# A change to a kernel

A Trainium2 kernel in raw Bass. Each change is traced through the code before it is run; then its result is given, and at the end why.

## The inputs

From the reference program:

~~~python
kernel_name = 'mk_seq_postln_d2_jaxref_r8_37ae21'
~~~

The reference program's inputs, by name, type and shape:

~~~text
L0_attn_x: float32 [4, 1024, 128]
L0_attn_t: float32 [512, 128]
L0_ffn_w_shared_in: float32 [128, 256]
L0_ffn_w_shared_out: float32 [128, 128]
L0_ffn_w1_shared: float32 [128, 256]
L0_ffn_w2: float32 [8, 128, 128]
L0_ffn_w_gate: float32 [128, 8]
L0_ffn_gate_bias: float32 [8]
L1_attn_phazor: float32 [128, 2]
L1_attn_phazor_init: float32 [128, 2]
L1_attn_last_conv_re: float32 [128]
L1_attn_last_conv_im: float32 [128]
L1_ffn_w_shared_in: float32 [128, 256]
L1_ffn_w_shared_out: float32 [128, 128]
L1_ffn_w1_shared: float32 [128, 256]
L1_ffn_w2: float32 [8, 128, 128]
L1_ffn_w_gate: float32 [128, 8]
L1_ffn_gate_bias: float32 [8]
~~~

## The kernel

This version passes the check below. Parts that the changes do not touch are left out, as marked.

~~~python
import itertools
import numpy as np
import concourse.bass as bass
from concourse import mybir
from contextlib import ExitStack
F32 = mybir.dt.float32
ALU = mybir.AluOpType
ACT = mybir.ActivationFunctionType
AX = mybir.AxisListType
ADD, SUB, MUL = ALU.add, ALU.subtract, ALU.mult
P = 128
BATCH, TIME = 4, 1024
TAPS = 512
CHUNKS = TIME // P
WIDE = BATCH * P
HALF = WIDE // 2
GROUP = 512
TILES = GROUP // P
EXPERTS = 8
HALF_EXPERTS = EXPERTS // 2
EPS = 1e-5
# ... lines 22 to 25 left out
ROOT_P = float(1.0 / np.sqrt(P))
GROUPS = 2 * BATCH
UNITS = 2 * GROUPS
ROUTES = 2 * BATCH
NT = 2 * TILES
LAST = UNITS - 1
PARTS = 2
PART_AT = [0, TILES - 1, TILES]
LOGITS = NT * EXPERTS
STRIP = 32
STRIPS = P // STRIP
STRIP_TOKENS = NT * P // STRIPS
DOUBLINGS = 10
# ... lines 39 to 69 left out
FWD_PARTS = [(0, 4), (4, 8), (8, LOADED)]
FWD_SLOT = {3: (0, 1, 1, 14), 1: (2, 3, 3, 15), 5: (4, 5, 5, 16), 2: (6, 17, 7, 18), 4: (8, 19, 9, 20), 0: (10, 11, 12, 13)}
INV_SLOT = {3: (0, 1, 14, 0), 1: (2, 3, 3, 15), 5: (4, 5, 5, 16), 2: (6, 7, 17, 18), 4: (8, 9, 19, 20), 0: (10, 11, 12, 13)}
# ... lines 73 to 81 left out
def constants():
    return {
# ... lines 84 to 86 left out
        "rank": np.tile(np.arange(EXPERTS, 0, -1, dtype=np.float32), (P, 1, 1)),
# ... lines 88 to 94 left out
ROUTES_OF = [(0, 1), (2,), (3,), (4,), (5,), (6,), (7,)]
# ... lines 96 to 99 left out
X_ORDER = [0, 2, 6, 4, 1, 5, 7, 3]
X_PARTS = [(0, 4), (4, 7), (7, 8)]
# ... lines 102 to 105 left out
SUMMED = [2, 4]
# ... lines 107 to 138 left out
def build(nc, d, out):
    ctx = ExitStack()
    with ctx:
        def sb(name, shape, dt=F32):
            return ctx.enter_context(nc.sbuf_tensor(name, shape, dt))
        def sem(name):
            return ctx.enter_context(nc.semaphore(name))
        xy = sb("xy", [P, 2, CHUNKS, HALF])
        def y_at(batch, first, count):
            return xy[:, batch // 2, first:first + count, batch % 2 * P:(batch % 2 + 1) * P]
        def y_chunk(batch, chunk):
            return xy[:, batch // 2, chunk, batch % 2 * P:(batch % 2 + 1) * P]
        def home(n, first=0, count=TILES):
            return y_at(n % GROUPS // 2, n % 2 * TILES + first, count)
# ... lines 153 to 157 left out
        def tile_at(half, at, other=None):
# ... lines 159 to 162 left out
        FWD_AT = {name: 12 + i for i, name in enumerate((
            "Fm", "Em", "Fp", "Ep", "s15", "d15", "d06", "d24", "H", "B", "F", "G", "E", "D", "A", "C", "x3"))}
        INV_AT = {name: at for at, name in zip([*range(12, 28), *range(30, 40)], (
# ... lines 166 to 176 left out
        wbc = [first[:, i * 4096:(i + 1) * 4096].rearrange("p (e c) -> p e c", e=EXPERTS) for i in range(2)]
# ... lines 178 to 188 left out
        UNITY = {1.0: ident[:], -1.0: filt[:, 0], 0.5: filt[:, 1], -0.5: filt[:, 2]}
# ... lines 190 to 196 left out
        xT = [sb(f"xT{k}", [P, GROUP]) for k in range(GROUPS)]
        shifted, expo, key, pick = (sb(n, [P, 2 * NT, EXPERTS]) for n in ("shifted", "expo", "key", "pick"))
        gate = sb("gate", [P, 4, EXPERTS, TILES])
        gateT = [sb(f"gateT{i}", [4 * EXPERTS * TILES, P]) for i in range(2)]
        peak, total, rtotal, top, peak2, top2 = (sb(n, [P, 2 * NT]) for n in ("peak", "total", "rtotal", "top", "peak2", "top2"))
        junk = [xT[4 + e // 3][:, e % 3 * P:(e % 3 + 1) * P] for e in range(1 + EXPERTS)]
        ssq, ve, rs = ([sb(f"{n}{i}", [P, TILES]) for i in range(2)] for n in ("ssq", "ve", "rs"))
        nm3, ssq3, ve3, rs3, sh3 = ([sb(f"{n}{i}", [P, TILES]) for i in range(2)]
# ... lines 205 to 209 left out
        half_neg, half_pos = sb("half_neg", [P, NT]), sb("half_pos", [P, 1])
# ... lines 211 to 217 left out
        factor = [xT[GROUPS - 2][:], xT[GROUPS - 1][:]]
        def table_tmp(j):
            return xT[4][:, 0:1 << j], xT[5][:, 0:1 << j]
        ps = [ctx.enter_context(nc.psum_tensor(f"ps{i}", [P, GROUP], F32)) for i in range(8)]
        def block_bank(half, kind, i):
            return ps[BANKS[half][TURNS[half].index((kind, i))]]
        t_ps = [ps[4], ps[5]]
# ... lines 225 to 230 stand in the diff
        r_turned = [ps[2][:, 0:2 * P] if r == 1 else route_ps[:, 2 * P:4 * P] for r in range(ROUTES)]
        def r_logit(r):
            return r_turned[r].rearrange("p (h j s) -> p j h s", h=2, j=STRIPS)[:, :, :, 0:EXPERTS]
        r_key, r_rest = route_ps[:, 0:2 * LOGITS], route_ps[:, 2 * LOGITS:4 * LOGITS]
        r_gateT = route_ps[:, 4 * LOGITS:4 * LOGITS + P]
        gates = nc.dram_tensor("gates", (ROUTES, 2 * EXPERTS * TILES, P), F32).ap()
        x_loaded = [[sem(f"x_loaded{h}_{n}") for n in range(len(X_PARTS))] for h in range(2)]
        t_loaded, param_loaded = sem("t_loaded"), sem("param_loaded")
        fwd_loaded = [sem(f"fwd_loaded{i}") for i in range(3)]
        fwd_made, inv_made = sem("fwd_made"), sem("inv_made")
        inv_loaded, const_loaded = sem("inv_loaded"), sem("const_loaded")
        weights_loaded = [sem(f"weights_loaded{l}") for l in range(2)]
        set_up, padded, rows_set = sem("set_up"), sem("padded"), sem("rows_set")
        tab_sums, factored = sem("tab_sums"), sem("factored")
        dve_t, fwd_step = sem("dve_t"), [sem(f"fwd_step{h}") for h in range(2)]
        unity_made, sums_done, sums_kept = sem("unity_made"), sem("sums_done"), sem("sums_kept")
        t_block, x_block, t_kept = sem("t_block"), sem("x_block"), sem("t_kept")
        products, spectra, z_block, z_kept = sem("products"), sem("spectra"), sem("z_block"), sem("z_kept")
        dve_inv, pool_inv = [sem(f"dve_inv{h}") for h in range(2)], sem("pool_inv")
        inv_scaled = sem("inv_scaled")
        pool_col, pool_tab, act_tab = sem("pool_col"), sem("pool_tab"), sem("act_tab")
        dve_ln1, pool_ln1 = sem("dve_ln1"), sem("pool_ln1")
        normed1 = [sem(f"normed1_{k}") for k in range(GROUPS)]
        mean_found, centred = sem("mean_found"), sem("centred")
        ch_ready, ch_copied = sem("ch_ready"), sem("ch_copied")
        logits_done, logits_kept, logits_turned = sem("logits_done"), sem("logits_kept"), sem("logits_turned")
# ... lines 257 to 268 stand in the diff
        def load_x(engine, half, part):
            lo, hi = X_PARTS[part]
            target = xy[:, half, lo:hi].rearrange("p n c -> p (n c)")
            if part == 2:
                target = tile_at(half, FWD_AT["x3"])
            first_ = P * HALF * (half * CHUNKS + lo)
            source = d["L0_attn_x"][first_:first_ + P * HALF * (hi - lo)].rearrange("(p c) -> p c", p=P)
            engine.dma_start(target, source).then_inc(x_loaded[half][part], 16)
        def load_fwd(engine, part):
            lo, hi = FWD_PARTS[part]
            source = d["fwd"][P * P * lo:P * P * hi].rearrange("(p n c) -> p n c", p=P, c=P)
            engine.dma_start(fwd[:, lo:hi], source).then_inc(fwd_loaded[part], 16)
# ... lines 281 to 289 left out
        def _(sp):
            sp.dma_start(t_in, d["L0_attn_t"]).then_inc(t_loaded, 16)
            load_fwd(sp, 0)
            for part in range(len(X_PARTS)):
                load_x(sp, 0, part)
            load_fwd(sp, 1)
            load_fwd(sp, 2)
            sp.dma_start(inv[:, 0:LOADED], d["inv"]).then_inc(inv_loaded, 16)
            for part in range(len(X_PARTS)):
                load_x(sp, 1, part)
            sp.dma_start(ident[:], d["ident"]).then_inc(const_loaded, 16)
            sp.dma_start(rank[:], d["rank"]).then_inc(const_loaded, 16)
            for l in range(2):
                name = f"L{l}_ffn_"
                sp.dma_start(w_sin[l][:], d[name + "w_shared_in"]).then_inc(weights_loaded[l], 16)
                sp.dma_start(w_rin[l][:], d[name + "w1_shared"]).then_inc(weights_loaded[l], 16)
                sp.dma_start(w_out[l][:, 0], d[name + "w_shared_out"]).then_inc(weights_loaded[l], 16)
                sp.dma_start(w_out[l][:, 1:], d[name + "w2"].rearrange("e h c -> h e c")).then_inc(weights_loaded[l], 16)
                sp.wait_ge(padded, 4)
                sp.dma_start(w_gate[l][:, 0:EXPERTS], d[name + "w_gate"]).then_inc(weights_loaded[l], 16)
                for j in range(STRIPS):
                    sp.dma_start(bias[l][STRIP * j:STRIP * j + EXPERTS],
                                 d[name + "gate_bias"].rearrange("(p o) -> p o", o=1)).then_inc(weights_loaded[l], 16)
            def write_gates(r):
                sp.wait_ge(gate_copied, r + 1)
# ... lines 315 to 326 stand in the diff
                    sp.wait_ge(gate_written[ROUTE_OF[r] % 2], 16 * (ROUTE_OF[r] // 2 + 1))
                if n >= 2:
                    sp.wait_ge(scaled, EXPERTS * (n - 2) + HALF_EXPERTS)
                spread_part(n, r, g, 0)
                if n >= 2:
                    sp.wait_ge(scaled, EXPERTS * (n - 1))
                spread_part(n, r, g, 1)
            def store(n):
                sp.wait_ge(normed, n + 1)
                b, g = (n - GROUPS) // 2, n % 2
                sp.dma_start(out_dram[:, b, g], home(n)).then_inc(stored, 16)
# ... lines 338 to 341 left out
            for n in range(UNITS):
                if n - 1 in ROUTE_SLOT:
                    write_gates(ROUTE_SLOT[n - 1])
                written = 2 * sum(k < n for k in ROUTE_SLOT) + 4
                while spread < min(n + 4, written):
                    spread_gates(spread)
                    spread += 1
                if n - 1 >= GROUPS:
                    store(n - 1)
            sp.wait_ge(normed, LAST + 1)
            sp.dma_start(out_dram[:, BATCH - 1, 1, 0:PART_AT[1]], home(LAST, 0, PART_AT[1])).then_inc(stored, 16)
            sp.wait_ge(stored, 16 * (GROUPS - 1 + PARTS))
        @block.tensor
        def _(pe):
            mm = nc.tensor.matmul
            def filter_block(i):
                k = ORDER[i]
                pe.wait_ge(dve_t, after(T_DVE, T_READY[k]))
                if i >= 2:
                    pe.wait_ge(t_kept, 2 * (i - 1))
                for o in range(2):
                    for q in range(2):
                        if k == 0:
                            last_ = mm(t_ps[i % 2][:, (2 * o + q) * P:(2 * o + q + 1) * P], fwd[:, FWD_SLOT[0][2 * q + o], :],
                                       t_u[:, 0, q, :], start=True, stop=True)
                        else:
                            last_ = mm(t_ps[i % 2][:, o * P:(o + 1) * P], fwd[:, FWD_SLOT[k][2 * o + q], :], t_u[:, k, q, :],
                                       start=(q == 0), stop=(q == 1))
                last_.then_inc(t_block, 1)
# ... lines 371 to 383 left out
            def transform_block(half, kind, i, between=None, pieces=1):
                k, turn = ORDER[i], TURNS[half].index((kind, i))
                bank_free(half, turn)
                if kind == "f":
# ... lines 388 to 391 left out
                    matrices, slots, source, done = fwd, FWD_SLOT[k], u[half][k], x_block
                else:
# ... lines 394 to 397 left out
                    matrices, slots, source, done = inv, INV_SLOT[k], spec[half][k], z_block
                for o in range(2):
                    target = block_bank(half, kind, i)[:, o * HALF:(o + 1) * HALF]
                    if k == 0 and kind == "f":
                        last_ = mm(target, matrices[:, slots[2 * o], :], source[o], start=True, stop=True)
                        continue
                    for piece, q in itertools.product(range(pieces), range(2)):
                        at = slice(piece * HALF // pieces, (piece + 1) * HALF // pieces)
                        rows = prod[i % 2][q][:, o * HALF:(o + 1) * HALF] if k == 0 else source[q]
                        last_ = mm(target[:, at], matrices[:, slots[2 * o + q], :], rows[:, at], start=(q == 0), stop=(q == 1))
                    if o == 0 and between:
                        between()
                last_.then_inc(done, 1)
            def add_rows(k, between=None):
                for o, terms in enumerate(ROW_SUMS[k]):
                    for n, (name, factor_) in enumerate(terms):
                        rows = xy[:, 1, X_ORDER.index(7)] if name == "x7" else tile_at(1, FWD_AT[name])
                        last_ = mm(ps[SUMMED.index(k)][:, o * HALF:(o + 1) * HALF], UNITY[factor_], rows,
# ... lines 416 to 418 left out
                last_.then_inc(sums_done, 1)
            def channels(norm, k):
# ... lines 421 to 423 left out
                elif norm == 2:
                    pe.wait_ge(normed, k + 1)
# ... lines 426 to 429 left out
                for t in range(TILES):
                    last_ = nc.tensor.transpose(to_ch[:, t * P:(t + 1) * P], home(k, t, 1).rearrange("p t c -> p (t c)"), ident[:])
                last_.then_inc(ch_ready, 1)
            def tokens3(m):
# ... lines 434 to 436 left out
                for t in range(TILES):
                    last_ = nc.tensor.transpose(to_tok3[:, t * P:(t + 1) * P], zT[m % 2][:, t * P:(t + 1) * P], ident[:])
                last_.then_inc(z_ready, 1)
            def logits(r):
# ... lines 441 to 446 left out
                for j in range(STRIPS):
                    x = xT[2 * (r % BATCH) + j // 2]
                    last_ = mm(r_strips[STRIP * j:STRIP * (j + 1)], w_gate[l][:],
                               x[:, j % 2 * STRIP_TOKENS:(j % 2 + 1) * STRIP_TOKENS], start=True, stop=True)
                last_.then_inc(logits_done, 1)
            def turn_logits(r):
# ... lines 453 to 455 left out
                for h in range(2):
                    last_ = nc.tensor.transpose(r_turned[r][:, h * P:(h + 1) * P], logit_rows[:, h * P:(h + 1) * P], ident[:])
                last_.then_inc(logits_turned, 1)
            def turn_gates(r):
                rows = len(ROUTES_OF[r]) * NT * EXPERTS
# ... lines 461 to 463 left out
            def project(n, target, weights):
                pieces = TILES if n == 0 else 1
                for piece in range(pieces):
                    at = slice(piece * GROUP // pieces, (piece + 1) * GROUP // pieces)
                    last_ = mm(target[:, at], weights, xT[n % GROUPS][:, at], start=True, stop=True)
# ... lines 469 to 487 left out
            def routed_gate(n):
                l, x = n // GROUPS, xT[n % GROUPS]
                pe.wait_ge(silu_done, 2 * n + 1)
                mm(gate_ps[:], w_rin[l][:, 0:P], x[:], start=True, stop=True).then_inc(gate_done, 1)
            def routed_up(n):
                l, x = n // GROUPS, xT[n % GROUPS]
# ... lines 494 to 505 left out
            def tile_rows(target, n, t):
                l, at = n // GROUPS, slice(t * P, (t + 1) * P)
                mm(target[:, at], h_shared[n % 2][:, at], w_out[l][:, 0], start=True, stop=False)
                for e in range(EXPERTS):
                    if t == 0:
                        pe.wait_ge(scaled, EXPERTS * n + e + 1)
                    last_ = mm(target[:, at], hs[(EXPERTS * n + e) % 16][:, at], w_out[l][:, 1 + e], start=False,
                               stop=(e == EXPERTS - 1))
                return last_
            def experts(n, between):
# ... lines 516 to 519 left out
                if n >= 2:
                    pe.wait_ge(normed, n - 1)
# ... lines 522 to 524 left out
                for t in range(TILES):
                    last_ = tile_rows(y_ps[n % 2], n, t)
                    if t == TILES - 1:
                        last_.then_inc(y_ready, 1)
                    for act_between in between.get(t, ()):
                        act_between()
            def last_experts():
                pe.wait_ge(normed, LAST - 1)
                pe.wait_ge(normed3, GROUPS)
                pe.wait_ge(h_done, 2 * LAST + 1)
                for part in range(PARTS):
                    for t in range(PART_AT[part], PART_AT[part + 1]):
                        last_ = tile_rows(last_y[part], LAST, t)
                    last_.then_inc(y_ready, 1)
            def slot(n):
                between = {t: [] for t in range(TILES)}
# ... lines 541 to 571 left out
                if n == LAST:
                    last_experts()
                else:
                    experts(n, between)
            def keep_running(count):
                for _ in range(count):
                    mm(to_ch[:, 0:P], idle_rows, idle_rows, start=True, stop=True)
            pe.wait_ge(rows_set, 1)
            keep_running(14)
            pe.wait_ge(fwd_made, 1)
# ... lines 582 to 589 stand in the diff
            transform_block(0, "f", 2)
            pe.wait_ge(fwd_made, 6)
            filter_block(4)
            filter_block(5)
            transform_block(0, "f", 3)
            transform_block(0, "f", 4)
            transform_block(0, "f", 5)
# ... lines 597 to 635 left out
        def _(act):
            run = nc.scalar.activation
            act.dma_start(params[:], d["params"]).then_inc(param_loaded, 16)
            def keep_filter(i):
                k = ORDER[i]
                act.wait_ge(t_block, i + 1)
                if k == 0:
                    run(t_spec[:, 0:4], t_ps[i % 2][:].rearrange("p (a c) -> p a c", a=4), ACT.Copy).then_inc(t_kept, 1)
                    return
                at = 3 * k + 1
                run(t_spec[:, at:at + 2], t_ps[i % 2][:, 0:2 * P].rearrange("p (a c) -> p a c", a=2), ACT.Copy).then_inc(t_kept, 1)
                run(t_spec[:, at + 2], t_ps[i % 2][:, 0:P], ACT.Copy).then_inc(t_kept, 1)
            def make_forward(part):
                act.wait_ge(fwd_loaded[part], 16)
                if part == 0:
                    run(fwd[:, 14:16], fwd[:, 0:3:2], ACT.Copy, scale=-1.0).then_inc(fwd_made, 1)
                if part == 1:
                    run(fwd[:, 16], fwd[:, 4], ACT.Copy, scale=-1.0).then_inc(fwd_made, 1)
                    run(fwd[:, 17], fwd[:, 7], ACT.Copy, scale=ROOT).then_inc(fwd_made, 1)
                    run(fwd[:, 18], fwd[:, 6], ACT.Copy, scale=-ROOT).then_inc(fwd_made, 1)
                if part == 2:
                    run(fwd[:, 19], fwd[:, 9], ACT.Copy, scale=ROOT).then_inc(fwd_made, 1)
                    run(fwd[:, 20], fwd[:, 8], ACT.Copy, scale=-ROOT).then_inc(fwd_made, 1)
            def make_inverse():
                act.wait_ge(inv_loaded, 16)
                run(inv[:, 14], inv[:, 1], ACT.Copy, scale=-1.0).then_inc(inv_made, 1)
                run(inv[:, 15:17], inv[:, 2:5:2], ACT.Copy, scale=-1.0).then_inc(inv_made, 1)
                run(inv[:, 17:20:2], inv[:, 7:10:2], ACT.Copy, scale=ROOT).then_inc(inv_made, 1)
                run(inv[:, 18:21:2], inv[:, 6:9:2], ACT.Copy, scale=-ROOT).then_inc(inv_made, 1)
            def keep_inverse(half, i):
                bank = block_bank(half, "i", i)
                act.wait_ge(z_block, 6 * half + i + 1)
                for o in range(2):
                    run(u[half][ORDER[i]][o], bank[:, o * HALF:(o + 1) * HALF], ACT.Copy).then_inc(z_kept, 1)
            def scale_differences():
                act.wait_ge(dve_inv[1], after(INV, "rm"))
                rows = tile_at(1, INV_AT["rm"], INV_AT["sm"])
                run(rows, rows, ACT.Copy, scale=ROOT).then_inc(inv_scaled, 1)
            def halve_sums():
                act.wait_ge(dve_inv[1], after(INV, "m"))
                run(tile_at(1, INV_AT["ph"], INV_AT["mh"]), tile_at(1, INV_AT["p"], INV_AT["m"]), ACT.Copy, scale=0.5).then_inc(
                    inv_scaled, 1)
            def keep_sums(k):
                n = SUMMED.index(k)
                act.wait_ge(sums_done, n + 1)
                run(tile_at(1, 2 * k, 2 * k + 1), ps[n][:].rearrange("p (i c) -> p i c", i=2), ACT.Copy).then_inc(sums_kept, 1)
            def centre_weights(l):
                act.wait_ge(weights_loaded[l], 16 * (5 + STRIPS))
                for e in range(1 + EXPERTS):
                    run(junk[e], w_out[l][:, e], ACT.Copy, scale=-1.0 / P, accum_out=w_mean[l][:, e:e + 1]).then_inc(mean_found, 1)
# ... lines 686 to 688 left out
            def normalise1(k):
                b, g = k // 2, k % 2
                act.wait_ge(pool_ln1, (ln1_piece(k) + 1) * 2)
                for t in range(TILES):
                    chunk = g * TILES + t
                    last_ = run(y_chunk(b, chunk), y_chunk(b, chunk), ACT.Identity,
                                bias=sh1[:, b, chunk:chunk + 1], scale=rs1[:, b, chunk:chunk + 1])
                last_.then_inc(normed1[k], 1)
            def copy_channels(norm, k):
                turn = CH_TURN[(norm, k)]
                act.wait_ge(ch_ready, turn + 1)
                if norm == 2:
                    if k >= 4:
                        act.wait_ge(driven, 2 * (k - 3))
                    target = x2T[k % 4]
                else:
# ... lines 705 to 708 left out
                    target = xT[k][:]
                run(target, to_ch[:], ACT.Copy).then_inc(ch_copied, 1)
# ... lines 711 to 720 left out
            def exponentials(r):
                count = len(ROUTES_OF[r])
                act.wait_ge(dve_gate, gate_steps(r) + 2 * count)
                run(expo[:, 0:count * NT], shifted[:, 0:count * NT], ACT.Exp).then_inc(exp_done, 1)
            def copy_gates(r):
# ... lines 726 to 728 left out
                rows = len(ROUTES_OF[r]) * NT * EXPERTS
                run(gateT[r % 2][0:rows], r_gateT[0:rows], ACT.Copy).then_inc(gate_copied, 1)
            def tile(n, t):
                return home(n, t, 1).rearrange("p t c -> p (t c)")
            def squares(n):
                act.wait_ge(summed, n + 1)
                if n >= 2:
                    act.wait_ge(pool_ve, n - 1)
                for t in range(TILES):
                    last_ = run(tile(n, t), y_ps[n % 2][:, t * P:(t + 1) * P], ACT.Square, scale=ROOT_P,
                                accum_out=ssq[n % 2][:, t:t + 1])
                last_.then_inc(squared, 1)
            def normalise(n):
                act.wait_ge(pool_rs, n + 1)
# ... lines 743 to 760 stand in the diff
                if m >= 2:
                    act.wait_ge(pool_rs3, 2 * (m - 1))
                for t in range(TILES):
                    run(tile(m, t), to_tok3[:, t * P:(t + 1) * P], ACT.Copy, scale=-1.0 / P,
                        accum_out=nm3[m % 2][:, t:t + 1]).then_inc(meant3, 1)
            def squares3(m):
                for t in range(TILES):
                    act.wait_ge(meant3, m * TILES + t + 1)
                    last_ = run(tile(m, t), to_tok3[:, t * P:(t + 1) * P], ACT.Square, bias=nm3[m % 2][:, t:t + 1],
                                accum_out=ssq3[m % 2][:, t:t + 1])
                last_.then_inc(squared3, 1)
            def normalise3(m):
                act.wait_ge(pool_rs3, 2 * (m + 1))
                for t in range(TILES):
                    last_ = run(tile(m, t), to_tok3[:, t * P:(t + 1) * P], ACT.Identity,
                                bias=sh3[m % 2][:, t:t + 1], scale=rs3[m % 2][:, t:t + 1])
                last_.then_inc(normed3, 1)
            def table_products(j):
# ... lines 779 to 782 left out
                run(cosT[:, n:2 * n], cosT[:, 0:n], ACT.Copy, scale=re).then_inc(act_tab, 1)
                run(tmp[0], sinT[:, 0:n], ACT.Copy, scale=im).then_inc(act_tab, 1)
                run(sinT[:, n:2 * n], sinT[:, 0:n], ACT.Copy, scale=re).then_inc(act_tab, 1)
                run(tmp[1], cosT[:, 0:n], ACT.Copy, scale=im).then_inc(act_tab, 1)
            def factor_products(half):
                at = slice(half * GROUP, (half + 1) * GROUP)
# ... lines 789 to 794 left out
                run(in_re[:, at], cosT[:, at], ACT.Copy, scale=phazor_init[:, 0:1]).then_inc(act_tab, 1)
                run(factor[0], sinT[:, at], ACT.Copy, scale=phazor_init[:, 1:2]).then_inc(act_tab, 1)
                run(in_im[:, at], cosT[:, at], ACT.Copy, scale=phazor_init[:, 1:2]).then_inc(act_tab, 1)
                run(factor[1], sinT[:, at], ACT.Copy, scale=phazor_init[:, 0:1]).then_inc(act_tab, 1)
# ... lines 799 to 863 left out
            for scale in (-1.0, 0.5, -0.5):
                run(UNITY[scale], ident[:], ACT.Copy, scale=scale).then_inc(unity_made, 1)
# ... lines 866 to 892 left out
            table_products(5)
            silu(1, 0)
            table_products(6)
            keep_inverse(1, 5)
            halve_sums()
            silu(1, 1)
            table_products(7)
# ... lines 900 to 910 stand in the diff
            tt, ts_ = nc.gpsimd.tensor_tensor, nc.gpsimd.tensor_scalar
            for l in range(2):
                nc.gpsimd.memset(w_gate[l][:], 0.0).then_inc(padded, 1)
                nc.gpsimd.memset(bias[l][:], 0.0).then_inc(padded, 1)
            nc.gpsimd.memset(half_neg[:], -0.5).then_inc(set_up, 1)
            nc.gpsimd.memset(eps[:], EPS).then_inc(set_up, 1)
            nc.gpsimd.memset(half_pos[:], 0.5).then_inc(set_up, 1)
            nc.gpsimd.memset(euler[:], float(np.e)).then_inc(set_up, 1)
# ... lines 919 to 921 left out
            def decay():
# ... lines 923 to 928 left out
                tt(col[:, 3:4], col[:, 2:3], half_pos[:, 0:1], ALU.pow).then_inc(pool_col, 1)
                tt(col[:, 4:5], col[:, 2:3], half_neg[:, 0:1], ALU.pow).then_inc(pool_col, 1)
                pool.wait_ge(pool_col, 4)
                ts_(powers[:, 0, 0:2], phazor, col[:, 4:5], None, MUL).then_inc(pool_col, 1)
                ts_(col[:, 5:6], col[:, 3:4], -1.0, None, MUL).then_inc(pool_col, 1)
                pool.wait_ge(pool_col, 6)
                tt(col[:, 6:7], euler[:, 0:1], col[:, 5:6], ALU.pow).then_inc(pool_col, 1)
                pool.wait_ge(pool_col, 7)
            def square_power(j):
# ... lines 938 to 941 left out
                ts_(powers[:, j + 1, 1:2], re, im, 2.0, MUL, MUL).then_inc(pool_tab, 1)
                pool.wait_ge(pool_tab, 2 + 4 * j + 3)
                tt(zr[:, j + 1:j + 2], powers[:, j, 2:3], powers[:, j, 3:4], SUB).then_inc(pool_tab, 1)
            def small_table(j):
                tmp = table_tmp(j)
                n, re, im = 1 << j, zr[:, j:j + 1], zi[:, j:j + 1]
                done = 2 + 4 * (DOUBLINGS - 1) + 6 * j
                pool.wait_ge(pool_tab, done)
                if j == 0:
                    pool.wait_ge(centred, 2 * (1 + EXPERTS))
                ts_(cosT[:, n:2 * n], cosT[:, 0:n], re, None, MUL).then_inc(pool_tab, 1)
                ts_(tmp[0], sinT[:, 0:n], im, None, MUL).then_inc(pool_tab, 1)
                ts_(sinT[:, n:2 * n], cosT[:, 0:n], im, None, MUL).then_inc(pool_tab, 1)
                ts_(tmp[1], sinT[:, 0:n], re, None, MUL).then_inc(pool_tab, 1)
                pool.wait_ge(pool_tab, done + 4)
# ... lines 957 to 963 left out
            def factor_sums(half):
                at = slice(half * GROUP, (half + 1) * GROUP)
# ... lines 966 to 1012 left out
            def scale_shift1(piece):
                b, first_, count = LN1_PIECES[piece]
                at = slice(first_, first_ + count)
                pool.wait_ge(dve_ln1, ln1_steps(piece + 1))
                tt(rs1[:, b, at], ve1[:, b, at], half_neg[:, 0:count], ALU.pow).then_inc(pool_ln1, 1)
                pool.wait_ge(pool_ln1, piece * 2 + 1)
                tt(sh1[:, b, at], nm1[:, b, at], rs1[:, b, at], MUL).then_inc(pool_ln1, 1)
            def root(n):
                pool.wait_ge(squared, n + 1)
                tt(ve[n % 2][:], ssq[n % 2][:], eps[:, 0:TILES], ADD).then_inc(pool_ve, 1)
                pool.wait_ge(pool_ve, n + 1)
# ... lines 1024 to 1037 stand in the diff
                pool.wait_ge(pool_ve3, m + 1)
                if m >= 2:
                    pool.wait_ge(normed3, m - 1)
                tt(rs3[m % 2][:], ve3[m % 2][:], half_neg[:, 0:TILES], ALU.pow).then_inc(pool_rs3, 1)
                pool.wait_ge(pool_rs3, 2 * m + 1)
                tt(sh3[m % 2][:], nm3[m % 2][:], rs3[m % 2][:], MUL).then_inc(pool_rs3, 1)
            def drive_state(m):
                lo, hi = m % 2 * GROUP, (m % 2 + 1) * GROUP
# ... lines 1046 to 1050 left out
                tt(drive[0][m % 2], x2T[m % 4], in_re[:, lo:hi], MUL).then_inc(driven, 1)
                tt(drive[1][m % 2], x2T[m % 4], in_im[:, lo:hi], MUL).then_inc(driven, 1)
            def turn_state(m):
                lo, hi = m % 2 * GROUP, (m % 2 + 1) * GROUP
                pool.wait_ge(scanned, 2 * m + 2)
                tt(drive[0][m % 2], state[0][:, lo:hi], cosT[:, lo:hi], MUL).then_inc(turned, 1)
                tt(drive[1][m % 2], state[1][:, lo:hi], sinT[:, lo:hi], MUL).then_inc(turned, 1)
# ... lines 1058 to 1103 left out
            for j in range(3, 7):
                table_sums(j)
            inverse_sums(2)
            table_sums(7)
            inverse_sums(3)
            table_sums(8)
            inverse_sums(4)
# ... lines 1111 to 1118 stand in the diff
            def filter_sums(piece):
                t = t_in
                A, C, Em, Ep = (t_w[:, i, :] for i in range(4))
                U = t_u
                t0, t1, t2, t3 = (t[:, T_ORDER.index(n), :] for n in range(4))
                if piece == 0:
                    dve.wait_ge(t_loaded, 16)
                    ts_(t0[0:1, :], t0[0:1, :], 1.0, None, ADD).then_inc(dve_t, 1)
# ... lines 1127 to 1129 left out
                if piece == 1:
                    stt(A, t2, 0.5, t0, MUL, ADD).then_inc(dve_t, 1)
                    stt(C, t1, 0.5, t3, MUL, ADD).then_inc(dve_t, 1)
                    dve.wait_ge(dve_t, after(T_DVE, "C"))
                    stt(U[:, 1], t[:, 1:4:2], ROOT, t_w[:, 0:2], MUL, ADD).then_inc(dve_t, 1)
                    stt(U[:, 5], t[:, 1:4:2], -ROOT, t_w[:, 0:2], MUL, ADD).then_inc(dve_t, 1)
                if piece == 2:
# ... lines 1137 to 1139 left out
                    stt(U[:, 2, 0, :], U[:, 4, 1, :], 0.5, Em, MUL, ADD).then_inc(dve_t, 1)
                    stt(U[:, 4, 0, :], U[:, 2, 1, :], -0.5, Ep, MUL, ADD).then_inc(dve_t, 1)
                    tt(U[:, 0, 0, :], Ep, U[:, 2, 1, :], ADD).then_inc(dve_t, 1)
                    tt(U[:, 0, 1, :], Em, U[:, 4, 1, :], SUB).then_inc(dve_t, 1)
            def forward_transform(half, piece):
# ... lines 1145 to 1152 left out
                def rows(k, i=0, other=None):
# ... lines 1154 to 1157 left out
                if piece == 0:
# ... lines 1159 to 1168 left out
                    tt(rows(3, 0, (3, 1)), at("d06", "H"), at("d24", "x3"), SUB).then_inc(step, 1)
                if piece == 1:
                    stt(at("A", "C"), at("d24", "H"), 0.5, at("d06", "x3"), MUL, ADD).then_inc(step, 1)
                    own("A")
                    stt(rows(1, 0, (1, 1)), at("B", "D"), ROOT, at("A", "C"), MUL, ADD).then_inc(step, 1)
                    stt(rows(5, 0, (5, 1)), at("B", "D"), -ROOT, at("A", "C"), MUL, ADD).then_inc(step, 1)
                if piece == 2 and half:
# ... lines 1176 to 1180 left out
                    tt(rows(0), at("Em"), at("Ep"), ADD).then_inc(step, 1)
                    tt(rows(0, 1), at("Em"), at("Ep"), SUB).then_inc(step, 1)
# ... lines 1183 to 1187 left out
                if piece == 3:
                    own("Fp")
                    tt(rows(0, 0, (2, 1)), at("Ep", "G"), at("Fp", "d24"), ADD).then_inc(step, 1)
                    stt(rows(2), at("Fm"), 0.5, at("Em"), MUL, ADD).then_inc(step, 1)
                    tt(rows(0, 1, (4, 1)), at("Em", "G"), at("Fm", "d24"), SUB).then_inc(step, 1)
                    stt(rows(4), at("Fp"), -0.5, at("Ep"), MUL, ADD).then_inc(step, 1)
# ... lines 1194 to 1208 left out
            def inverse_transform(half, part):
# ... lines 1210 to 1218 left out
                if part == 0:
# ... lines 1220 to 1224 left out
                    stt(at("g", "r"), at("a", "cc"), 0.5, block_(3), MUL, SUB).then_inc(step, 1)
# ... lines 1226 to 1255 left out
            def moments1(piece):
                b, first_, count = LN1_PIECES[piece]
                at, here = slice(first_, first_ + count), slice(b * NT + first_, b * NT + first_ + count)
                stats, sums = stats1[:, here], sums1[:, here]
                done = ln1_steps(piece)
                if b // 2:
                    dve.wait_ge(pool_inv, len(INV_SUMS))
                else:
                    dve.wait_ge(dve_inv[0], after(INV, "y1") if first_ + count == TILES else len(INV))
                for n in range(count):
                    nc.vector.bn_stats(stats[:, n, :], y_chunk(b, first_ + n)).then_inc(dve_ln1, 1)
                even, odd = stats[:, :, 1:3], stats[:, :, 4:6]
                done += count
                dve.wait_ge(dve_ln1, done)
                tt(sums, even, odd, ADD).then_inc(dve_ln1, 1)
                tt(dm1[:, b, at], even[:, :, 0], odd[:, :, 0], SUB).then_inc(dve_ln1, 1)
                dve.wait_ge(dve_ln1, done + 1)
                ts_(nm1[:, b, at], sums[:, :, 0], -0.5, None, MUL).then_inc(dve_ln1, 1)
                dve.wait_ge(dve_ln1, done + 2)
                stt(qm1[:, b, at], dm1[:, b, at], 0.25, dm1[:, b, at], MUL, MUL).then_inc(dve_ln1, 1)
                ts_(se1[:, b, at], sums[:, :, 1], 1.0 / P, EPS, MUL, ADD).then_inc(dve_ln1, 1)
                dve.wait_ge(dve_ln1, done + 5)
                tt(ve1[:, b, at], se1[:, b, at], qm1[:, b, at], ADD).then_inc(dve_ln1, 1)
            def normalise_rows(k):
                b, g = k // 2, k % 2
                dve.wait_ge(pool_ln1, (ln1_piece(k) + 1) * 2)
                for t in range(TILES):
                    chunk = g * TILES + t
                    last_ = ts_(y_chunk(b, chunk), y_chunk(b, chunk), rs1[:, b, chunk:chunk + 1],
                                sh1[:, b, chunk:chunk + 1], MUL, ADD)
                last_.then_inc(normed1[k], 1)
            def best(target, source):
                nc.vector.tensor_reduce(target, source, AX.X, ALU.max).then_inc(dve_gate, 1)
            def route_first(r):
                batches = ROUTES_OF[r]
                done, count = gate_steps(r), len(batches) * NT
                def own(n):
                    dve.wait_ge(dve_gate, done + n)
                def all_(tile):
                    return tile[:, 0:count]
                def over_experts(ap):
                    return ap.unsqueeze(2).to_broadcast([P, count, EXPERTS])
                def strips(ap):
                    return ap.rearrange("p (j h) -> p j h", h=2)
                key_ = r_key.rearrange("p (a e) -> p a e", e=EXPERTS)[:, 0:count]
# ... lines 1301 to 1304 left out
                for i, b in enumerate(batches):
                    at = slice(i * NT, (i + 1) * NT)
                    tt(shifted[:, at].rearrange("p (j h) e -> p j h e", h=2), r_logit(b),
                       strips(peak[:, at]).unsqueeze(3).to_broadcast([P, STRIPS, 2, EXPERTS]), SUB).then_inc(dve_gate, 1)
                first_ = 2 * len(batches)
                own(first_)
                stt(key_, all_(shifted), 0.0, rank[:].to_broadcast([P, count, EXPERTS]), ALU.is_equal, MUL).then_inc(dve_gate, 1)
                own(first_ + 1)
                best(all_(top), key_)
                own(first_ + 2)
                tt(key_, key_, over_experts(all_(top)), ALU.is_equal).then_inc(dve_gate, 1)
            def route_second(r):
                batches = ROUTES_OF[r]
                done, count = gate_steps(r) + 2 * (len(batches) - 1), len(batches) * NT
                def own(n):
                    dve.wait_ge(dve_gate, done + n)
                def all_(tile):
                    return tile[:, 0:count]
                def over_experts(ap):
                    return ap.unsqueeze(2).to_broadcast([P, count, EXPERTS])
                key_, rest = (ap.rearrange("p (a e) -> p a e", e=EXPERTS)[:, 0:count] for ap in (r_key, r_rest))
                ranks = rank[:].to_broadcast([P, count, EXPERTS])
# ... lines 1327 to 1331 left out
                stt(rest, key_, -2.0, all_(expo), MUL, ADD).then_inc(dve_gate, 1)
# ... lines 1333 to 1350 left out
                tt(gate[:, 0:groups].rearrange("p g e t -> p g t e"), key_.rearrange("p (g t) e -> p g t e", t=TILES),
                   over_experts(all_(rtotal)).rearrange("p (g t) e -> p g t e", t=TILES), MUL).then_inc(dve_gate, 1)
            def hidden(n, kind):
                dve.wait_ge(up_done, 2 * n + kind + 1)
                dve.wait_ge(silu_done, 2 * n + kind + 1)
                if kind == 0:
                    target, up = h_shared[n % 2], shared_ps[:]
                else:
                    target = up = routed_ps(n)[:]
                tt(target, up, sil[kind], MUL).then_inc(h_done, 1)
            def scale_rows(n, between):
                dve.wait_ge(h_done, 2 * n + 2)
                rows = routed_ps(n)
                if n == 1:
# ... lines 1365 to 1372 stand in the diff
            def tiles(ap):
                return ap.rearrange("p (t c) -> p t c", c=P)
# ... lines 1375 to 1385 stand in the diff
            def scan(m):
                lo, hi = m % 2 * GROUP, (m % 2 + 1) * GROUP
                dve.wait_ge(pool_col, 13)
                for part in range(2):
                    dve.wait_ge(driven, 2 * m + part + 1)
                    if m >= 2:
                        dve.wait_ge(turned, 2 * m - 3 + part)
                    if m % 2:
                        dve.wait_ge(scanned, 2 * m - 1 + part)
                    start = state[part][:, lo - 1:lo] if m % 2 else col[:, 10 + part:11 + part]
                    nc.vector.tensor_tensor_scan(state[part][:, lo:hi], col[:, 6:7].to_broadcast([P, GROUP]),
# ... lines 1397 to 1452 left out
            inverse_transform(1, 0)
            inverse_transform(1, 1)
            hidden(0, 1)
            scale_rows(0, {})
            hidden(1, 0)
            hidden(1, 1)
# ... lines 1459 to 1466 stand in the diff
PARAMS = ["L1_attn_phazor", "L1_attn_phazor_init", "L1_attn_last_conv_re", "L1_attn_last_conv_im"]
def laid_out(name, value):
    if name == "L0_attn_x":
        x = value.reshape(2, 2, CHUNKS, P, P).transpose(3, 0, 2, 1, 4)[:, :, X_ORDER]
        x = x.reshape(P, 2, CHUNKS, HALF)
        return np.concatenate([in_parts(x[:, half], X_PARTS) for half in range(2)])
# ... lines 1473 to 1475 left out
def kernel(**inputs):
# ... lines 1477 to 1480 left out
    params = np.hstack([inputs[n].reshape(P, -1) for n in PARAMS])
    for name, value in [(n, inputs[n]) for n in INPUTS] + [("params", params)] + list(constants().items()):
        a = np.ascontiguousarray(laid_out(name, value))
# ... lines 1484 to 1489 left out
~~~

## The check

Each version is built for the chip and then run in the instruction-level simulator with its race detector on. The run must end, and the outputs must be finite and agree with the reference within bounds. A version can fail by a data race, a semaphore race, a deadlock, NaN or inf, wrong values, a read of memory that it has not written, or a refusal by the build. The simulator fills memory that was never written with NaN and refuses most reads of bytes that still belong to an earlier tile.

## Change 1, to the kernel above

~~~diff
--- before.py
+++ after.py
@@ -225,6 +225,7 @@
         gate_ps, shared_ps, y_ps, to_tok3, to_ch, route_ps = ps[0], ps[1], [ps[3], ps[4]], ps[5], ps[6], ps[7]
         idle_rows = xT[GROUPS - 1][:, 0:P]
         last_y = [ps[4], ps[5]]
+        last_sum, last_square = xT[0][:, 0:P + 1], xT[1][:, 0:P + 1]
         def routed_ps(n):
             return to_tok3 if n == 1 else ps[2]
         r_strips = route_ps[:, 0:STRIP_TOKENS]
@@ -257,12 +258,14 @@
         dve_gate, exp_done = sem("dve_gate"), sem("exp_done")
         gate_turned, gate_copied = sem("gate_turned"), sem("gate_copied")
         gate_written = [sem(f"gate_written{i}") for i in range(2)]
+        first_spread = [sem(f"first_spread{pair}") for pair in range(EXPERTS // 2)]
         spread_done = [[sem(f"spread_done{i}_{part}") for part in range(2)] for i in range(2)]
         gate_done, up_done, silu_done, h_done = (sem(n) for n in ("gate_done", "up_done", "silu_done", "h_done"))
         scaled, y_ready, summed = sem("scaled"), sem("y_ready"), sem("summed")
         squared, pool_ve, pool_rs, normed = sem("squared"), sem("pool_ve"), sem("pool_rs"), sem("normed")
         driven, scanned, turned, subbed = sem("driven"), sem("scanned"), sem("turned"), sem("subbed")
         z_ready, z_added = sem("z_ready"), sem("z_added")
+        last_squared, last_normed = sem("last_squared"), sem("last_normed")
         meant3, squared3, pool_ve3, pool_rs3, normed3 = sem("meant3"), sem("squared3"), sem("pool_ve3"), sem("pool_rs3"), sem("normed3")
         stored = sem("stored")
         out_dram = out.rearrange("b (g n p) c -> p b g n c", p=P, g=2)
@@ -315,12 +318,17 @@
                 batches = ROUTES_OF[r]
                 target = gates[batches[0]:batches[-1] + 1].rearrange("r a c -> (r a) c")
                 sp.dma_start(target, gateT[r % 2][0:len(batches) * NT * EXPERTS]).then_inc(gate_written[r % 2], 16)
+            def spread_rows(n, r, g, first_, count, done):
+                first_row = (g * EXPERTS + first_) * TILES
+                rows = gates[r, first_row:first_row + count * TILES].rearrange("a c -> (a c)")
+                target = wbc[n % 2][:, first_:first_ + count]
+                sp.dma_start(target.rearrange("p e c -> p (e c)"), rows.partition_broadcast(P)).then_inc(done, 16)
             def spread_part(n, r, g, part):
-                first_row = (2 * g + part) * HALF_EXPERTS * TILES
-                rows = gates[r, first_row:first_row + HALF_EXPERTS * TILES].rearrange("a c -> (a c)")
-                target = wbc[n % 2][:, part * HALF_EXPERTS:(part + 1) * HALF_EXPERTS]
-                sp.dma_start(target.rearrange("p e c -> p (e c)"), rows.partition_broadcast(P)).then_inc(
-                    spread_done[n % 2][part], 16)
+                if n == 0:
+                    for pair in (2 * part, 2 * part + 1):
+                        spread_rows(n, r, g, 2 * pair, 2, first_spread[pair])
+                    return
+                spread_rows(n, r, g, part * HALF_EXPERTS, HALF_EXPERTS, spread_done[n % 2][part])
             def spread_gates(n):
                 r, g = n // 2, n % 2
                 if g == 0:
@@ -582,8 +590,9 @@
             filter_block(0)
             filter_block(1)
             keep_running(6)
+            pe.wait_ge(fwd_made, 2)
+            filter_block(2)
             pe.wait_ge(fwd_made, 4)
-            filter_block(2)
             filter_block(3)
             transform_block(0, "f", 0)
             transform_block(0, "f", 1)
@@ -743,18 +752,17 @@
                 for t in range(TILES):
                     last_ = run(tile(n, t), y_ps[n % 2][:, t * P:(t + 1) * P], ACT.Copy, scale=rs[n % 2][:, t:t + 1])
                 last_.then_inc(normed, 1)
-            def last_squares(part):
-                act.wait_ge(summed, LAST + part + 1)
-                if part == 0:
-                    act.wait_ge(pool_ve, LAST - 1)
-                for t in range(PART_AT[part], PART_AT[part + 1]):
-                    last_ = run(tile(LAST, t), last_y[part][:, t * P:(t + 1) * P], ACT.Square, scale=ROOT_P,
+            def last_squares():
+                act.wait_ge(summed, LAST + 2)
+                act.wait_ge(pool_ve, LAST - 1)
+                for t in range(PART_AT[1]):
+                    last_ = run(tile(LAST, t), last_y[0][:, t * P:(t + 1) * P], ACT.Square, scale=ROOT_P,
                                 accum_out=ssq[LAST % 2][:, t:t + 1])
                 last_.then_inc(squared, 1)
-            def last_normalise(part):
-                act.wait_ge(pool_rs, LAST + part + 1)
-                for t in range(PART_AT[part], PART_AT[part + 1]):
-                    last_ = run(tile(LAST, t), last_y[part][:, t * P:(t + 1) * P], ACT.Copy, scale=rs[LAST % 2][:, t:t + 1])
+            def last_normalise():
+                act.wait_ge(pool_rs, LAST + 1)
+                for t in range(PART_AT[1]):
+                    last_ = run(tile(LAST, t), last_y[0][:, t * P:(t + 1) * P], ACT.Copy, scale=rs[LAST % 2][:, t:t + 1])
                 last_.then_inc(normed, 1)
             def means3(m):
                 act.wait_ge(z_added, m + 1)
@@ -900,11 +908,9 @@
             table_products(8)
             for n in range(UNITS):
                 slot(n)
-            for part in range(PARTS):
-                last_squares(part)
-            for part in range(PARTS):
-                last_normalise(part)
-            act.wait_ge(normed, LAST + PARTS)
+            last_squares()
+            last_normalise()
+            act.wait_ge(last_normed, 1)
             act.dma_start(out_dram[:, BATCH - 1, 1, PART_AT[1]:TILES], home(LAST, PART_AT[1], TILES - PART_AT[1])).then_inc(stored, 16)
         @block.gpsimd
         def _(pool):
@@ -1024,14 +1030,16 @@
                 if n >= 2:
                     pool.wait_ge(normed, n - 1)
                 tt(rs[n % 2][:], ve[n % 2][:], half_neg[:, 0:TILES], ALU.pow).then_inc(pool_rs, 1)
-            def last_root(part):
-                at = slice(PART_AT[part], PART_AT[part + 1])
-                pool.wait_ge(squared, LAST + part + 1)
+            def last_roots():
+                at = slice(0, PART_AT[1])
+                pool.wait_ge(squared, LAST + 1)
                 tt(ve[LAST % 2][:, at], ssq[LAST % 2][:, at], eps[:, at], ADD).then_inc(pool_ve, 1)
-                pool.wait_ge(pool_ve, LAST + part + 1)
-                if part == 0:
-                    pool.wait_ge(normed, LAST - 1)
+                pool.wait_ge(pool_ve, LAST + 1)
+                pool.wait_ge(normed, LAST - 1)
                 tt(rs[LAST % 2][:, at], ve[LAST % 2][:, at], half_neg[:, at], ALU.pow).then_inc(pool_rs, 1)
+                at = slice(PART_AT[1], TILES)
+                pool.wait_ge(last_squared, 1)
+                tt(rs[LAST % 2][:, at], ssq[LAST % 2][:, at], half_neg[:, at], ALU.pow).then_inc(pool_rs, 1)
             def root3(m):
                 pool.wait_ge(squared3, m + 1)
                 ts_(ve3[m % 2][:], ssq3[m % 2][:], 1.0 / P, EPS, MUL, ADD).then_inc(pool_ve3, 1)
@@ -1111,8 +1119,7 @@
             first_state()
             for n in range(UNITS):
                 slot(n)
-            for part in range(PARTS):
-                last_root(part)
+            last_roots()
         @block.vector
         def _(dve):
             tt, ts_, stt = nc.vector.tensor_tensor, nc.vector.tensor_scalar, nc.vector.scalar_tensor_tensor
@@ -1365,8 +1372,10 @@
                     dve.wait_ge(spectra, spectra_after(1, BLOCKS - 2))
                     dve.wait_ge(z_kept, 24)
                 for e in range(EXPERTS):
-                    if e % HALF_EXPERTS == 0:
-                        dve.wait_ge(spread_done[n % 2][e // HALF_EXPERTS], 16 * (n // 2 + 1))
+                    if n == 0 and e % 2 == 0:
+                        dve.wait_ge(first_spread[e // 2], 16)
+                    if n and e % HALF_EXPERTS == 0:
+                        dve.wait_ge(spread_done[n % 2][e // HALF_EXPERTS], 16 * (n // 2 + n % 2))
                     tt(hs[(EXPERTS * n + e) % 16], rows[:], wbc[n % 2][:, e], MUL).then_inc(scaled, 1)
                     if e in between:
                         between[e]()
@@ -1375,11 +1384,23 @@
             def add_input(n):
                 dve.wait_ge(y_ready, n + 1)
                 tt(tiles(y_ps[n % 2][:]), tiles(y_ps[n % 2][:]), home(n), ADD).then_inc(summed, 1)
-            def last_input(part):
-                lo, hi = PART_AT[part], PART_AT[part + 1]
-                y = tiles(last_y[part][:])[:, lo:hi]
-                dve.wait_ge(y_ready, LAST + part + 1)
-                tt(y, y, home(LAST, lo, hi - lo), ADD).then_inc(summed, 1)
+            def last_tile(t):
+                return home(LAST, t, 1).rearrange("p t c -> p (t c)")
+            def last_inputs():
+                y = tiles(last_y[0][:])[:, 0:PART_AT[1]]
+                nc.vector.memset(last_sum[:, P:P + 1], float(np.sqrt(P * EPS))).then_inc(summed, 1)
+                dve.wait_ge(y_ready, LAST + 1)
+                tt(y, y, home(LAST, 0, PART_AT[1]), ADD).then_inc(summed, 1)
+                t = PART_AT[1]
+                dve.wait_ge(y_ready, LAST + PARTS)
+                tt(last_sum[:, 0:P], last_y[1][:, t * P:(t + 1) * P], last_tile(t), ADD).then_inc(summed, 1)
+                dve.wait_ge(summed, LAST + 3)
+                dve.wait_ge(pool_ve, LAST - 1)
+                stt(last_square, last_sum, 1.0 / P, last_sum, MUL, MUL, accum_out=ssq[LAST % 2][:, t:t + 1]).then_inc(last_squared, 1)
+            def last_rows():
+                t = PART_AT[1]
+                dve.wait_ge(pool_rs, LAST + 2)
+                ts_(last_tile(t), last_sum[:, 0:P], rs[LAST % 2][:, t:t + 1], None, MUL).then_inc(last_normed, 1)
             def add_tokens(m):
                 dve.wait_ge(z_ready, m + 1)
                 tt(tiles(to_tok3[:]), tiles(to_tok3[:]), home(m), ADD).then_inc(z_added, 1)
@@ -1459,8 +1480,8 @@
             scale_rows(1, {})
             for n in range(UNITS):
                 slot(n)
-            for part in range(PARTS):
-                last_input(part)
+            last_inputs()
+            last_rows()
 INPUTS = ["L0_attn_x", "L0_attn_t", "L0_ffn_w_shared_in", "L0_ffn_w_shared_out", "L0_ffn_w1_shared", "L0_ffn_w2",
           "L0_ffn_w_gate", "L0_ffn_gate_bias", "L1_ffn_w_shared_in", "L1_ffn_w_shared_out", "L1_ffn_w1_shared", "L1_ffn_w2",
           "L1_ffn_w_gate", "L1_ffn_gate_bias"]
~~~

### Trace

1. The hunks, in order.
- Names: `last_sum` = `xT[0][:, 0:129]`, `last_square` = `xT[1][:, 0:129]`.
- Semaphores: four `first_spread`, plus `last_squared` and `last_normed`.
- SP: unit 0 spreads its gates as four two-expert DMAs into `wbc[0]`; other units keep two halves.
- PE: `filter_block(2)` moves ahead of the wait `fwd_made` 4, behind a new wait for 2.
- ACT: `last_squares` and `last_normalise` cover tiles 0 to 2 only; the final store waits for `last_normed`.
- Pool: `last_roots` handles columns 0:3, then column 3.
- DVE: `scale_rows` waits change, and `last_inputs` and `last_rows` replace `last_input`.

2. Semaphore supply. The printed declarations total 92 with the four `spread_done` counted, and six more make 98. The Trainium skill's overview gives 256 per NeuronCore. No SBUF is added, since both new names are views.

3. Spread addresses. Unit 0 has r=0, g=0. Part 0 gives pairs 0 and 1, with `first_` 0 and 2; part 1 gives pairs 2 and 3, with `first_` 4 and 6. Rows start at 0, 8, 16 and 24, eight rows of 128 each, so 1024 elements. The target `wbc[0][:, first_:first_+2]` has 2*512 = 1024. For other units `(g*8 + part*4)*4` equals the old `(2*g+part)*16`. Bytes and shapes agree.

4. Spread counts. Unit 0 no longer increments `spread_done[0]`. Unit 2 then brings it to 16, and DVE waits `16*(1+0)`. Unit 4 gives 32 against 16*2, and unit 14 gives 112 against 16*7. On odd units, unit 1 gives 16 against `16*(0+1)`, unit 3 gives 32 against 16*2, and unit 15 gives 128 against 16*8. Each `first_spread` gets one DMA, 16, and DVE waits 16 at e = 0, 2, 4, 6.

5. Can the second fill of `wbc[0]` overtake the first? For n=2, SP waits `scaled` 4 before experts 0 to 3 and 8 before experts 4 to 7. Those products each followed `first_spread[0..3]`, so the earlier DMA writes and the DVE reads are both done.

6. Does `filter_block(2)` read unfinished matrices? `ORDER` is left out. `FWD_SLOT` is keyed in the sequence 3, 1, 5, 2, 4, 0, and that matches the old waits: blocks 2 and 3 behind 4, blocks 4 and 5 behind 6. Block 2 is then k=5, slots 4, 5, 5, 16. `fwd_made` reaches 1 after slots 14 and 15, and 2 after slot 16, whose ACT instruction follows `act.wait_ge(fwd_loaded[1], 16)`. Slots 4 and 5 come from that same load. Slots 17 and 18 are counts 3 and 4, and block 3 (k=2, slots 6, 17, 7, 18) still follows the wait for 4.

7. Bank reuse and blocking for that move. Block 2 writes `t_ps[0]` after `t_kept` 2, both copies of block 0. PE's sequence is now strictly less blocked before block 2, while block 3 needs exactly what it needed, so no new cycle arises.

8. `last_sum` lifetime. Is `xT[0]` still being read when the memset writes it? The printed PE readers are unit 8's projections and `logits(4)`. DVE has passed `add_input(14)`, which waits `y_ready` 15. The TensorE page states that matmuls complete in program order, so unit 8's reads are done. `xT[1]` is read by unit 9 and `logits(4)`, covered likewise. `junk`, `table_tmp`, `factor` and `idle_rows` use `xT[4]` to `xT[7]`.

9. `summed` counts. The slots leave 15. The memset makes 16, the three-tile add 17, the last add 18. All are DVE instructions in order. ACT waits `LAST + 2` = 17, which requires the three-tile add and not just the memset. DVE itself waits 18 before `stt`, so column 128 and columns 0:128 are both written before they are read.

10. `y_ready` counts. The slots give 15, part 0 gives 16, part 1 gives 17. The first add waits 16, and the second waits `LAST + PARTS` = 17. The second reads `ps[5]` columns 384:512, which is where `tile_rows(last_y[1], LAST, 3)` writes.

11. Bank conflicts. During the first add DVE uses `ps[4]` while PE writes `ps[5]`. After it, ACT reads `ps[4]` while DVE reads `ps[5]`, and only after PE has finished. ACT's earlier `to_tok3` reads are closed by PE's `normed3` wait. No bank is shared.

12. The `ssq[1]` and `rs[1]` chain. DVE writes `ssq[1][:, 3:4]` after `pool_ve` 14, so Pool has read unit 13's value. ACT writes columns 0:3 behind the same wait. Pool: `squared` 16, add, `pool_ve` 16, `normed` 14, pow, `pool_rs` 16; then `last_squared` 1, pow on column 3, `pool_rs` 17. ACT waits 16 and DVE waits 17. The `normed` 14 wait also covers column 3, because it stands earlier on the same queue.

13. Arithmetic. The appended value is sqrt(128*1e-5), whose square over 128 is 1e-5. The accumulator therefore holds mean square plus EPS if `accum_out` sums, and Pool rightly adds no eps. The Trainium skill does not say which reduction this builder picks for `scalar_tensor_tensor`; the operand is otherwise an ordinary fp32 [P,1]. This stays a small uncertainty. Both SBUF inputs are the same view, so they share a quadrant.

14. Output tile. `last_rows` writes `home(15, 3)`. Its last reader is the DVE add behind `summed` 18, already waited for. ACT now writes only tiles 0 to 2, and its scratch Square there follows the add that read them. ACT's DMA waits `last_normed` 1. SP waits `normed` 16, supplied by the single increment of `last_normalise`. Stores number 7 + 2 = 9, matching `GROUPS - 1 + PARTS` = 9.

15. Cycles at the tail. PE feeds DVE, DVE feeds ACT by `summed` 17 and Pool by `last_squared`; ACT feeds Pool by `squared` 16; Pool feeds ACT and DVE. DVE's only upstream waits on Pool before `last_squared` are `pool_ve` 14, from unit 13. The chain ends.

16. Weighing. No fault was found in counts, addresses or lifetimes. The riskiest new access is the `stt` read of `last_sum` with its overwrite of retired `xT` memory, closed by `dve.wait_ge(summed, LAST + 3)` and the earlier `y_ready` 15. What remains is the accumulator's meaning and the omitted `ORDER`. The forecast is a pass.

Verdict before the run: it passes the check (chance of passing: 88 in 100).

### Result

The version passed the check. It also gave the right result on a Trainium2 chip.

## Why change 1 passed

A near version failed with a data race:

~~~text
PsumBankConflict: PSUM bank conflict (core 0): Activation READ(ps4) and the earlier DVE READ(ps4) both use PSUM bank 4, partitions 0-31, and nothing orders them: the earlier instruction is DVE instruction #478 and engine Activation is only synchronized with DVE instructions through #475.
[cut]
~~~

From that version to this one:

~~~diff
--- before.py
+++ after.py
@@ -358,5 +358,4 @@
                     store(n - 1)
             sp.wait_ge(normed, LAST + 1)
-            sp.wait_ge(last_normed, 1)
             sp.dma_start(out_dram[:, BATCH - 1, 1, 0:PART_AT[1]], home(LAST, 0, PART_AT[1])).then_inc(stored, 16)
             sp.wait_ge(stored, 16 * (GROUPS - 1 + PARTS))
@@ -763,5 +762,5 @@
             def last_normalise():
                 act.wait_ge(pool_rs, LAST + 1)
-                for t in range(PART_AT[1] - 1):
+                for t in range(PART_AT[1]):
                     last_ = run(tile(LAST, t), last_y[0][:, t * P:(t + 1) * P], ACT.Copy, scale=rs[LAST % 2][:, t:t + 1])
                 last_.then_inc(normed, 1)
@@ -912,5 +911,5 @@
             last_squares()
             last_normalise()
-            act.wait_ge(last_normed, 2)
+            act.wait_ge(last_normed, 1)
             act.dma_start(out_dram[:, BATCH - 1, 1, PART_AT[1]:TILES], home(LAST, PART_AT[1], TILES - PART_AT[1])).then_inc(stored, 16)
         @block.gpsimd
@@ -1401,6 +1400,4 @@
             def last_rows():
                 t = PART_AT[1]
-                dve.wait_ge(pool_rs, LAST + 1)
-                ts_(last_tile(t - 1), last_y[0][:, (t - 1) * P:t * P], rs[LAST % 2][:, t - 1:t], None, MUL).then_inc(last_normed, 1)
                 dve.wait_ge(pool_rs, LAST + 2)
                 ts_(last_tile(t), last_sum[:, 0:P], rs[LAST % 2][:, t:t + 1], None, MUL).then_inc(last_normed, 1)
~~~

The place where this could most easily have broken is bank `ps[4]` at the tail, where DVE adds the input and ACT then squares and normalises. One wait orders them: `act.wait_ge(summed, LAST + 2)` is 17, and the memset makes 16 while the three-tile add makes 17, so ACT starts after DVE's add. After that add DVE never touches `ps[4]`. Its only later PSUM read is `last_y[1]` (`ps[5]`); its other operands are in SBUF, and `last_rows` takes its rows from `last_sum[:, 0:P]`. ACT alone reads `ps[4]`, through `for t in range(PART_AT[1])`.

The near version had DVE normalise tile 2 from `last_y[0]`, gated by `pool_rs` 16, while ACT normalised tiles 0 and 1 from the same bank behind the same count. Neither waited for the other. The message names exactly this: Activation READ(ps4) against DVE instruction #478, with ACT synchronised only through #475. Counting memset, add, add, `stt`, `ts_` back from #478, #475 is likely the three-tile add that makes `summed` 17.

The deciding rule is in the Trainium skill's PSUM page: two engines may not be in one bank and 32-partition quadrant at once, even when both only read and the columns differ. The message applies it to two reads.

The trace in hindsight. Step 11, with the `summed` 17 count of step 9, decided it. One phrase in step 11 is false: "only after PE has finished". That holds for DVE's read of `ps[5]`, behind `y_ready` 17, but ACT's gate `summed` 17 needs only `y_ready` 16, so PE may still be writing `ps[5]` while ACT reads `ps[4]`. The banks differ, so nothing breaks.

The other counts recompute: 92 + 6 = 98 semaphores, `pool_rs` 16 and 17, 7 + 2 = 9 stores. The pass settles step 13's doubt: `accum_out` sums as needed. Step 6 inferred `ORDER`, which is left out, and steps 8, 9 and 15 rest on unprinted `slot` bodies; the pass agrees with them.

To carry over. When the tail of a kernel is split between ACT and DVE, list every PSUM bank each still reads after their last common wait. Two reads of different columns in one bank need an order too.
